# A change to a kernel

A Trainium2 kernel in raw Bass. Each change is traced through the code before it is run; then its result is given, and at the end why.

## The inputs

The reference program's inputs, by name, type and shape:

~~~text
L0_attn_hidden_states: float32 [1, 1024, 512]
L0_attn_qkv_w: float32 [12288, 512]
L0_attn_out_w: float32 [512, 4096]
L0_attn_gate_w: float32 [4096, 512]
L0_attn_norm_w: float32 [4096]
L0_ffn_w1: float32 [1376, 512]
L0_ffn_w3: float32 [1376, 512]
L0_ffn_w2: float32 [512, 1376]
L0_ffn_lora_A1: float32 [16, 512]
L0_ffn_lora_B1: float32 [1376, 16]
L0_ffn_lora_A3: float32 [16, 512]
L0_ffn_lora_B3: float32 [1376, 16]
L0_ffn_lora_A2: float32 [16, 1376]
L0_ffn_lora_B2: float32 [512, 16]
L1_attn_w_qkv: float32 [1536, 512]
L1_attn_q_ln_w: float32 [512]
L1_attn_q_ln_b: float32 [512]
L1_attn_k_ln_w: float32 [512]
L1_attn_k_ln_b: float32 [512]
L1_attn_w_out: float32 [512, 512]
L1_ffn_inter_w: float32 [512, 2048]
L1_ffn_inter_b: float32 [2048]
L1_ffn_output_w: float32 [2048, 512]
L1_ffn_output_b: float32 [512]
~~~

## The kernel

This version passes the check below. Parts that the changes do not touch are left out, as marked.

~~~python
import concourse.bass as bass
from concourse import mybir
from contextlib import ExitStack
F32 = mybir.dt.float32
F32R = mybir.dt.float32r
BF16 = mybir.dt.bfloat16
ALU = mybir.AluOpType
ACT = mybir.ActivationFunctionType
AX = mybir.AxisListType
P = 128
T = 1024
NT = T // P
D = 512
KT = D // P
BANK = 512
# ... lines 16 to 27 left out
LO = slice(32, 64)
LO_S = slice(64, 96)
# ... lines 30 to 42 left out
def take_wait(nc, top, step):
    if not isinstance(step, int):
        nc.gpsimd.tensor_tensor(top["tick"][:, :], top["neg_half"][:, 0:1], top["neg_half"][:, 1:2], ALU.mult)
class Sems:
# ... lines 47 to 49 left out
    def __call__(self, name):
        if name not in self._known:
            self._known[name] = self._nc.alloc_semaphore(name=f"{self._stage}_{name}")
        return self._known[name]
    def _clear(self):
        self._nc.clear_and_free_semaphores(list(self._known.values()))
        self._nc.all_engine_barrier()
def ln_vector(nc, dve, s, b, tiles, x_ready=None, after=None):
# ... lines 58 to 67 left out
    for i, t in enumerate(tiles):
# ... lines 69 to 75 left out
def ln_gpsimd(nc, pool, s, b, tiles, t):
    one, i = slice(t, t + 1), tiles.index(t)
# ... lines 78 to 86 left out
def ln_scalar(nc, act, s, b, tiles, after=None):
    for i in range(len(tiles) + 1):
# ... lines 89 to 95 left out
        if i >= 1:
            u = tiles[i - 1]
            act.wait_ge(s("ln_transposed"), i)
            nc.scalar.copy(b["xh_h"][:, :, u * P:(u + 1) * P], b["bank"](u).rearrange("p (k q) -> p k q", k=KT)
# ... lines 100 to 102 left out
def ln_tensor(nc, pe, s, b, tiles, some):
    for t in some:
        pe.wait_ge(s("ln_normed"), tiles.index(t) + 1)
        for k in range(KT):
            last = nc.tensor.transpose(b["bank"](t)[:, k * P:(k + 1) * P], b["xn"][:, tiles.index(t) % 2, k * P:(k + 1) * P],
                                       b["ident"][:, :])
# ... lines 109 to 127 left out
def stage_attention0(nc, top, a):
# ... lines 129 to 131 left out
    with ctx:
# ... lines 133 to 136 left out
        ps = ctx.enter_context(nc.psum_tensor("a0_ps", [P, 8, BANK], F32))
# ... lines 138 to 143 left out
        tt_h, tt_l = sb("tt_h", [P, 4, 2, BANK], F32R), sb("tt_l", [P, 4, 2, BANK], F32R)
# ... lines 145 to 158 left out
        part = sb("part", [P, 2, BANK])
# ... lines 160 to 168 left out
        ident = top["ident"]
# ... lines 170 to 173 left out
        halves = lambda ap: [ap[:, 0:BANK], ap[:, BANK:T]]
# ... lines 175 to 177 left out
        X1, X2 = slice(0, BANK), slice(BANK, T)
# ... lines 179 to 186 left out
        def qk_pair(g, j, last=False):
# ... lines 188 to 191 left out
        def _(sp):
# ... lines 193 to 205 left out
            for i, t in enumerate(TO):
                sp.dma_start(x[:, t, :], x_dram[t * P:(t + 1) * P, :]).then_inc(s(f"x_in{t}"), 16)
                if i == 0:
                    sp.dma_start(ident[:, :], top["ident_dram"]).then_inc(s("ident_in"), 16)
# ... lines 210 to 220 left out
            def step(g, j, first, last):
                if j == 0:
# ... lines 223 to 236 left out
                    for i in range(2):
                        if first and i == 1:
                            sp.wait_ge(s("wg0_split"), 1)
                        elif last:
                            sp.wait_ge(s("o_ready"), 4 * g - 1 + i)
                        elif not first:
# ... lines 243 to 282 left out
        def _(pool):
            nc.gpsimd.memset(top["neg_half"][:, :], -0.5).then_inc(s("pool_const"), 1)
            pool.wait_ge(s("pool_const"), 1)
            def both(to_h, to_l, src, done, hi, n):
# ... lines 287 to 304 left out
            def split_pair(g, i, plain_ahead=False):
# ... lines 306 to 309 left out
                elif not (isinstance(p, int) and p == 0):
                    pool.wait_ge(s("p7"), p)
                take_wait(nc, top, p)
                both(w_h[:, 0:A12], w_l[:, 0:A12], raw[:, 0:A12], "wx_ready", "wx_hi", p)
                if plain_ahead:
                    pool.wait_ge(s("plain_done"), 2)
                elif not (isinstance(p, int) and p == 0):
                    pool.wait_ge(s("p4"), p)
                take_wait(nc, top, p)
                both(w_h[:, A12:WP], w_l[:, A12:WP], raw[:, A12:WP], "wy_ready", "wy_hi", p)
            def split_v(g, k, loaded):
# ... lines 321 to 324 left out
                both(wv_h[:, k, :], wv_l[:, k, :], raw_s[:, k % 2, :], "wv_ready", "wv_hi", n - 2)
            def split_o(g, j, loaded):
                m = G4 * g + j
                pool.wait_ge(s(f"raw_s_in{j % 2}"), 16 * (loaded + (j % 2)))
                if not (isinstance(m, int) and m < 2):
                    pool.wait_ge(s("out_done"), 2 * m if isinstance(m, int) and m % 2 == 0 else 8 * g + 2 * (j - j % 2))
                take_wait(nc, top, m)
                both(o_h[:, j % 2, :], o_l[:, j % 2, :], raw_s[:, j % 2, :], "o_ready", "o_hi", m)
            ln_gpsimd(nc, pool, s, b, TO, TO[0])
            for k in (2, 3):
                pool.wait_ge(s(f"first_v_in{k}"), 16)
                both(wv_h[:, k, :], wv_l[:, k, :], first_v[k], "wv_ready", "wv_hi", k - 2)
# ... lines 337 to 340 left out
            both(o_h[:, 0, :], o_l[:, 0, :], raw_s[:, 1, :], "wg0_split", "wg0_hi", 0)
# ... lines 342 to 402 left out
        def _(act):
            def t_high(i):
                act.wait_ge(s("t_made"), i + 1)
                src = (qT, kT)[i % 2][:, :].rearrange("p (a k q) -> p a k q", a=4, k=2)
                nc.scalar.copy(tt_h[:, :, :, i * P:(i + 1) * P], src).then_inc(s("t_hi"), 1)
# ... lines 408 to 417 left out
            def q_and_k(p, n):
                act.wait_ge(s("p1"), p + 1)
                if not (isinstance(n, int) and n == 0):
                    act.wait_ge(s("scores_done"), n)
                    act.wait_ge(s("q_decayed"), n)
                nc.scalar.copy(U1_QK, C11).then_inc(s("e1"), 1)
# ... lines 424 to 429 left out
            def gates(p, n, one, two):
                act.wait_ge(s("p1"), p + 1)
                act.wait_ge(s("attn_done"), n)
                nc.scalar.copy(U1_G, C11).then_inc(s("e1"), 1)
# ... lines 434 to 437 left out
            def plain_gate(done, to):
                for i, bank in enumerate((C11, C12)):
                    act.wait_ge(s("plain_done"), done)
                    nc.scalar.activation(halves(to)[i], bank, ACT.Tanh, scale=0.5
# ... lines 442 to 445 left out
            def values(g):
                for i in range(4):
                    act.wait_ge(s("v_made"), 4 * g + 5 + i)
                    nc.scalar.activation(v_nat[:, 2 * i:2 * i + 2, :].rearrange("p a b -> p (a b)"),
                                         UNIT[i % 2], ACT.Silu).then_inc(s("v_ready"), 1)
            def step(g, j, first, last):
# ... lines 452 to 455 left out
                if j == 0 and not first:
                    values(g)
# ... lines 458 to 479 left out
        def _(dve):
# ... lines 481 to 488 left out
            def t_low(i):
                dve.wait_ge(s("t_hi"), i + 1)
                src = (qT, kT)[i % 2][:, :].rearrange("p (a k q) -> p a k q", a=4, k=2)
                to = slice(i * P, (i + 1) * P)
                nc.vector.tensor_tensor(tt_l[:, :, :, to], src, tt_h[:, :, :, to], ALU.subtract).then_inc(s("t_lo"), 1)
            def differences(t):
# ... lines 495 to 502 left out
                to = (qT, kT)[i % 2]
                t1, t2, t3, t4 = [to[:, 256 * n:256 * (n + 1)] for n in range(4)]
# ... lines 505 to 520 left out
            def sums(p, u1, sq_free):
                dve.wait_ge(s("e1"), p + 1)
                dve.wait_ge(s("p6"), p + 1)
                if not (isinstance(sq_free, int) and sq_free <= 0):
# ... lines 525 to 529 left out
            def more_sums(p, n, to22):
                dve.wait_ge(s("u3"), p + 1)
                dve.wait_ge(s("p5"), p + 1)
                if not (isinstance(n, int) and n == 0):
# ... lines 534 to 536 left out
            def last_sums(p, n, u1, to11, to12, to21):
# ... lines 538 to 541 left out
                if not (isinstance(n, int) and n == 0):
# ... lines 543 to 560 left out
            def add_square(n):
                dve.wait_ge(s("squared"), n)
                if not (isinstance(n, int) and n == 1):
                    dve.wait_ge(s("sq_added"), n - 1)
                nc.vector.tensor_tensor(sq_sum[:, :], sq_sum[:, :], sq, ALU.add).then_inc(s("sq_added"), 1)
            def gate_high(n, jp, pairs):
                nwcol = nw_half[:, n - 1:n] if isinstance(n, int) else nw_half[:, bass.ds(n - 1, 1)]
                dve.wait_ge(s("gated"), n)
                if jp % 2 == 0 and not (isinstance(pairs, int) and pairs == 0):
                    dve.wait_ge(s("out_done"), 4 * pairs)
                nc.vector.tensor_scalar(g_h[:, jp % 2, :], TH[jp][:, :], nwcol, None, ALU.mult).then_inc(s("g_hi"), 1)
            def gate_low(n, jp):
                nwcol = nw_half[:, n - 1:n] if isinstance(n, int) else nw_half[:, bass.ds(n - 1, 1)]
# ... lines 574 to 577 left out
            def add_out(pair, i, units=(UNIT[0], UNIT[1], UNIT[0], UNIT[1])):
                if i == 0 and not (isinstance(pair, int) and pair == 0):
# ... lines 580 to 661 left out
        def _(pe):
            def product(name):
                out, at = ps[:, BANKS[name], :], FACTOR[name]
                for k in range(2):
                    w = slice(at + k * P, at + (k + 1) * P)
# ... lines 667 to 689 left out
            def plain(a_h, a_l, at):
                for k in range(KT):
                    for half, out in enumerate((C11, C12)):
                        q, w = slice(half * BANK, (half + 1) * BANK), slice(at[k], at[k] + P)
# ... lines 694 to 697 left out
            def project_v(t, bank, parts=range(KT)):
                q = slice(t * P, (t + 1) * P)
# ... lines 700 to 703 left out
            def output_pair(pair, free):
                pe.wait_ge(s("g_ready"), 2 * pair + 2)
                pe.wait_ge(s("o_ready"), 2 * pair + 2)
                for i in range(4):
# ... lines 708 to 710 left out
                    for c in range(2):
                        t = slice((2 * i + c) * P, (2 * i + c + 1) * P)
                        out = UNIT[i % 2][:, c * BANK:(c + 1) * BANK]
# ... lines 714 to 722 left out
            def attend(n, jp):
# ... lines 724 to 726 left out
                for c in range(NC):
                    q = slice(c * P, (c + 1) * P)
# ... lines 729 to 733 left out
            def score(n, start):
                pe.wait_ge(s("k_ready"), n + 1)
                if not start:
                    pe.wait_ge(s("state_done"), n)
                for c in range(NC):
                    q = slice(c * P, (c + 1) * P)
                    last = nc.tensor.transpose(TU[:, q], kT[:, q], ident[:, :])
                last.then_inc(s("keys_turned"), 1)
                if not start:
                    pe.wait_ge(s("gated"), n)
                for c in range(NC):
                    q = slice(c * P, (c + 1) * P)
                    last = nc.tensor.matmul(SC[:, q], kT[:, q], qT[:, q], start=True, stop=True)
                last.then_inc(s("scores_done"), 1)
            def step(g, j, first, last):
# ... lines 749 to 754 left out
                elif j == 0:
                    free = after_out(8 * g - 4)
                elif j == 1 and not first:
                    free = after_out(8 * g)
                elif j == 3 and last:
# ... lines 760 to 790 left out
                score(n, start)
# ... lines 792 to 824 left out
            def last_out(t, h):
                q = slice(t * P, (t + 1) * P)
# ... lines 827 to 853 left out
def stage_ffn0(nc, top, a):
    w1_dram, w3_dram, w2_dram, lora_b2_dram = (a[n] for n in ("f0_w1", "f0_w3", "f0_w2", "f0_lora_b2"))
    ctx = ExitStack()
    with ctx:
# ... lines 858 to 860 left out
        ps = ctx.enter_context(nc.psum_tensor("f0_ps", [P, 8, BANK], F32))
# ... lines 862 to 876 left out
        silu = sb("silu", [P, 2, BANK])
        g = sb("g", [P, BANK])
# ... lines 879 to 884 left out
        half_of = lambda half: slice(half * BANK, (half + 1) * BANK)
        @block.sync
        def _(sp):
# ... lines 888 to 902 left out
        def _(pool):
# ... lines 904 to 926 left out
            def split_next(k):
                w = slice(k * D, (k + 1) * D)
# ... lines 929 to 955 left out
        def _(act):
# ... lines 957 to 971 left out
        def _(dve):
# ... lines 973 to 982 left out
            def product(f, half):
# ... lines 984 to 990 left out
                to = half_of(half)
                nc.vector.tensor_copy(g_h[:, f, to], g[:, :]).then_inc(s("g_hi"), 1)
                dve.wait_ge(s("g_hi"), n + 1)
                nc.vector.tensor_tensor(g_l[:, f, to], g[:, :], g_h[:, f, to], ALU.subtract).then_inc(s("g_split"), 1)
# ... lines 995 to 1004 left out
        def _(pe):
            def lowered(half):
# ... lines 1007 to 1009 left out
                for k in range(KT):
                    c = slice(k * LR, (k + 1) * LR)
                    last = mm3(nc, LOW[half], la_h[:, c], la_l[:, c], xh_h[:, k, q], xh_l[:, k, q], k == 0, k == KT - 1)
                last.then_inc(s("low_done"), 1)
            def hidden(w, f, half):
# ... lines 1015 to 1022 left out
                for k in range(KT):
                    c = slice(k * P, (k + 1) * P)
# ... lines 1025 to 1055 left out
            def out(f, i):
                q = slice(i * P, (i + 1) * P)
# ... lines 1058 to 1082 left out
        attn = attention1_heads(nc, top, ctx, a)
        attention1_out(nc, top, attn, a["a1_wout"], a["f1_w1"])
R = 8
PROJ = 6
QK = 2 * NT
TURNS = [(m, 8 * c + 4 * half, b) for c, half, m in ((0, 0, 7), (0, 1, 10), (1, 0, 14), (1, 1, 18)) for b in range(KT)]
TURNS = [(m + b // 2, first, b) for m, first, b in TURNS]
AFTER = 3 * NT - 2
PROJ_BANK = [m % PROJ if m < AFTER else m - AFTER for m in range(3 * NT)]
AUG = 16
MAXROW = 4
ROWS = AUG + 3 * DH1
BIG = 1e30
QUADS = H1 // 4
PAIRS = H1 // 2
STEPS = [(kt, kt * P, BANK - kt * P) for kt in range(4)]
STEPS += [(kt, max(BANK, kt * P), T - max(BANK, kt * P)) for kt in range(NT)]
NS = len(STEPS)
PIECES = [(4, 0, BANK, False), (0, 0, P, True), (5, 0, BANK, False), (4, 1, P, True),
          (6, 0, BANK, False), (1, 0, 2 * P, True), (7, 0, BANK, False), (5, 1, 2 * P, True),
          (3, 0, BANK, True), (2, 0, 3 * P, True), (7, 1, BANK, True), (6, 1, 3 * P, True)]
PIECES = [(h, *piece) for piece in PIECES for h in range(2)]
NP = len(PIECES)
AHEAD = 8
V_AT = {2 + 3 * i: (AFTER + i // KT, i % KT) for i in range(2 * KT)}
def units(m):
    return [u for u, (at, _, _) in enumerate(TURNS) if at == m]
def counted():
    at = {}
    def count(*item):
        at[item] = len(at)
    def pieces(p, k0, k1):
        for k in range(k0, k1 if p < PAIRS else k0):
            count(p, k)
    pieces(0, 0, NP)
    pieces(1, 0, 2)
    count("row", 0)
    pieces(1, 2, NP)
    pieces(2, 0, 2)
    count("row", 1)
    pieces(2, 2, AHEAD)
    for g in range(QUADS):
        p, q = 2 * g + 2, 2 * g + 3
        pieces(p, AHEAD, 16)
        if g:
            count("out", g - 1, 1)
        pieces(p, 16, NP)
        pieces(q, 0, 2)
        if p < PAIRS:
            count("row", p)
        pieces(q, 2, 8)
        count("out", g, 0)
        pieces(q, 8, NP)
        pieces(q + 1, 0, 2)
        if q < PAIRS:
            count("row", q)
        pieces(q + 1, 2, AHEAD)
    count("out", QUADS - 1, 1)
    return at
MAX_AT = counted()
def paced(g):
    if g == QUADS - 1:
        return [0] * 3 + [1] * 9 + [2] * 12
    items = list(MAX_AT)
    first = MAX_AT[(2 * g + 2, AHEAD)]
    last = MAX_AT[(2 * g + 4, AHEAD)] if g < QUADS - 2 else MAX_AT[("row", 2 * g + 3)] + 1
    worth = [PIECES[i[1]][3] + 70 if isinstance(i[0], int) else 350 for i in items[first:last]]
    length = sum(2 * n + 100 for _, _, n in STEPS) * 2
    upto, now = [], 0
    for _, _, n in STEPS:
        for _ in range(2):
            now += 2 * n + 100
            upto.append(sum(sum(worth[:i]) * length < now * sum(worth) for i in range(len(worth))))
    return upto
def attention1_heads(nc, top, outer, a):
    def on(name, shape, dt=F32):
        return outer.enter_context(nc.sbuf_tensor(f"a1_{name}", shape, dt))
    on_xh = [on(n, [P, T], F32R) for n in ("K3", "Q3", "K4", "Q4", "K5", "Q5")]
    pr = [on(f"pr{i}", [P, 4, BANK]) for i in (2, 0, 1)]
    on_raw = [on(n, [P, T], F32R) for n in ("K0", "Q0")]
    over_w = ExitStack()
    with over_w:
        w_h, w_l = [[top[f"a1_w_{n}"], over_w.enter_context(nc.sbuf_tensor(f"a1_w_{n}1", [P, KT * D], F32R))]
                    for n in "hl"]
    attn = outer.enter_context(nc.sbuf_tensor("a1_attn", [P, NT, D], F32))
    ctx = ExitStack()
    with ctx:
# ... lines 1170 to 1173 left out
        ps = ctx.enter_context(nc.psum_tensor("a1_ps", [P, 8, BANK], F32))
        S = [ps[:, 2 * i:2 * i + 2, :] for i in range(2)]
        M = [ps[:, 4 + i, :] for i in range(3)]
        O = ps[:, 7, :]
        V1 = DH1 + 1
        SETS, SLOTS = 6, 3
# ... lines 1180 to 1183 left out
        mask = sb("mask", [P, BANK])
        later = sb("later", [P, P])
        identb, laterb = sb("identb", [P, P], BF16), sb("laterb", [P, P], BF16)
# ... lines 1187 to 1189 left out
        mx2 = [sb(f"mx2_{i}", [P, 2, NT, 2]) for i in range(2)]
# ... lines 1191 to 1194 left out
        with early:
# ... lines 1196 to 1198 left out
            full = over("full", [P, 2, BANK])
            xn = over("xn", [P, 2, D])
        on_cl = [sb(n, [P, T], F32R) for n in ("K1", "Q1", "K2", "Q2")]
        osb = [sb(f"osb{i}", [P, BANK]) for i in range(2)]
        masked = sb("masked", [P, 3, BANK], BF16)
        KTs, QT = [(on_raw + on_cl + on_xh)[i::2] for i in range(2)]
# ... lines 1205 to 1207 left out
        ident = top["ident"]
        by_head = lambda ap: ap.rearrange("p (h d) -> p h d", h=H1)
        block = ctx.enter_context(nc.Block())
        def target(u, part):
            _, first, feature = TURNS[u]
            c, t = first // NT, first % NT
            return turned["qk"[c] + part][:, feature, t * P:t * P + BANK]
        def score_at(g, n, i):
            return 2 * NS * g + 2 * n + i
        def stack(queue, p, kind, heads=range(2)):
            tiles, parts = ((KTs, ("k_h", "k_l", "k_h")), (QT, ("q_h", "q_h", "q_l")))[kind]
            to, landed = tiles[p % SETS].bitcast(F32), s(f"stack_in{p % SETS}")
            if p < SETS:
                if kind:
                    queue.wait_ge(s("set_clear" if p < 3 else "late_clear"), p % 3 + 1)
                elif p == 0:
                    queue.wait_ge(qs("w_split"), 2 * KT)
                elif p < 3:
# ... lines 1226 to 1229 left out
            for h in heads:
                e, r = 2 * p + h, ROWS * h
                block, first = divmod(e * DH1, P)
                for n, part in enumerate(parts):
                    at = r + AUG + n * DH1
                    queue.dma_start(to[at:at + DH1, :], turned[part].bitcast(F32)[first:first + DH1, block, :]
                                    ).then_inc(landed, 16)
                if kind == 0:
                    queue.dma_start(to[r:r + 2, :], slopes[0].bitcast(F32)[2 * e:2 * e + 2, :]).then_inc(landed, 16)
                    if p < SETS:
                        queue.dma_start(to[r + 2:r + AUG, :], slopes[0].bitcast(F32)[KBASE:KBASE + AUG - 2, :]
                                        ).then_inc(landed, 16)
                else:
                    if p < SETS:
                        queue.dma_start(to[r:r + 2, :], slopes[1].bitcast(F32)[QBASE:QBASE + 2, :]).then_inc(landed, 16)
                    queue.dma_start(to[r + 2:r + 5, :], slopes[1].bitcast(F32)[3 * e:3 * e + 3, :]).then_inc(landed, 16)
        def stacked(p):
            return 320 + 256 * (p // SETS)
        @block.sync
        def _(sp):
            for c in (1, 2):
# ... lines 1251 to 1253 left out
                if c == 1:
# ... lines 1255 to 1258 left out
                    sp.dma_start(later[:, :], a["a1_later"]).then_inc(s("later_in"), 16)
            def stack_both(p):
                if p < PAIRS:
                    g, i = divmod(p - SETS, 2)
                    sp.wait_ge(s("score_made"), score_at(g, NS - 1, i) + 1)
                    for kind in range(2):
                        stack(sp, p, kind)
            def max_row(p):
                sp.wait_ge(s("max_taken"), MAX_AT[("row", p)] + 1)
                for h in range(2):
                    row = ROWS * h + MAXROW
                    sp.dma_start(QT[p % SETS][row:row + 1, :].bitcast(F32).rearrange("o (t q) -> o t q", t=NT),
                                 crow[p % 2][NT * h:NT * h + NT, :].bitcast(F32)).then_inc(s(f"max_in{p % SETS}"), 16)
# ... lines 1272 to 1282 left out
            for g in range(QUADS - 1):
# ... lines 1284 to 1290 left out
        def _(pool):
            def split(c, tiles=range(KT)):
                pool.wait_ge(qs("raw_in"), 16 * c)
                for k in tiles:
                    w = slice(k * D, (k + 1) * D)
# ... lines 1296 to 1299 left out
            def moments(m):
                r = slice(m % R, m % R + 1)
# ... lines 1302 to 1335 left out
            for i in range(3, SETS):
                nc.gpsimd.memset(QT[i].bitcast(F32)[:, :], 0.0).then_inc(s("late_clear"), 1)
            for g in range(QUADS):
# ... lines 1339 to 1342 left out
        def _(act):
            ln_scalar(nc, act, qs, b, A1_LATE)
            def high(u):
                _, first, feature = TURNS[u]
# ... lines 1347 to 1353 left out
            def exp(g, n, i):
                at = score_at(g, n, i)
                act.wait_ge(s("score_made"), at + 1)
                if NS * g + n >= SLOTS:
                    act.wait_ge(s("values_done"), NS * g + n - SLOTS + 1)
                width = STEPS[n][2]
                skip = max(0, 2 * P - width)
                nc.scalar.activation(pr[n % SLOTS][:, 2 * i:2 * i + 2, 0:width], S[at % 2][:, :, skip:skip + width],
                                     ACT.Exp, scale=0.25).then_inc(s("score_taken"), 1)
            def take_output(g, half):
                act.wait_ge(s("values_done"), NS * g + (4, NS)[half])
                if g:
                    act.wait_ge(s("max_made"), MAX_AT[("out", g - 1, half)] + 1)
                nc.scalar.copy(osb[half][:, :], O).then_inc(s("o_taken"), 1)
            for m in range(3 * NT):
                for u in units(m):
                    high(u)
                if m < QK:
                    r = m % R
                    act.wait_ge(qs("sh"), m + 1)
                    nc.scalar.activation(cl[:, r, :], cl[:, r, :], ACT.Identity, bias=sh[:, r:r + 1],
                                         scale=rs[:, r:r + 1]).then_inc(qs("normed"), 1)
            stack(act, 0, 0, (1,))
            stack(act, 1, 0)
            stack(act, 2, 0)
            nc.scalar.copy(identb[:, :], ident[:, :]).then_inc(s("later_ready"), 1)
            act.wait_ge(s("later_in"), 16)
            nc.scalar.copy(laterb[:, :], later[:, :]).then_inc(s("later_ready"), 1)
            act.wait_ge(qs("proj_done"), 3 * NT)
            act.wait_ge(qs("turned_lo"), 16)
            for g in range(QUADS):
                for n in range(NS):
                    exp(g, n, 0)
                    exp(g, n, 1)
                    if n == 0 and g:
                        take_output(g - 1, 1)
                    if n == 4:
                        take_output(g, 0)
            take_output(QUADS - 1, 1)
        @block.vector
        def _(dve):
            nc.vector.memset(v1[:, :, :, DH1:DH1 + 1], 1.0).then_inc(qs("ones"), 1)
            for i in range(2):
                nc.vector.memset(mx2[i][:, :, :, :], BIG).then_inc(s("mx2_clear"), 1)
            ln_vector(nc, dve, qs, b, A1_LATE)
            def whole(u):
                _, first, feature = TURNS[u]
                c = first // NT
                dve.wait_ge(qs("turned_hi"), u + 1)
# ... lines 1403 to 1411 left out
            def clear(i):
                nc.vector.memset(QT[i].bitcast(F32)[:, :], 0.0).then_inc(s("set_clear"), 1)
            for m in range(AFTER):
                r = m % R
                if m < QK:
# ... lines 1417 to 1419 left out
                    if m >= R:
                        dve.wait_ge(qs("turned"), sum(first < m - R + 1 for _, first, _ in TURNS))
# ... lines 1422 to 1424 left out
                    nc.vector.bn_stats(st[:, r, :], cl[:, r, :]).then_inc(qs("st"), 1)
                    dve.wait_ge(qs("st"), m + 1)
                    nc.vector.bn_aggr(mv[:, r, :], st[:, r, :]).then_inc(qs("stats"), 1)
                else:
                    take_v(m)
                for u in units(m):
                    whole(u)
                if m == QK - 1:
                    dve.wait_ge(qs("w_split"), 2 * KT)
                    clear(0)
                if m == QK:
                    dve.wait_ge(qs("turned"), 12)
                    clear(1)
            dve.wait_ge(qs("turned"), 16)
            clear(2)
            dve.wait_ge(qs("full"), 16)
            nc.vector.memset(O, 0.0).then_inc(s("o_clear"), 1)
            dve.wait_ge(s("mx2_clear"), 2)
            def maximum(p, k):
                at = MAX_AT[(p, k)]
                h, t, c, width, diagonal = PIECES[k]
                dve.wait_ge(s("max_made"), at + 1)
                if k == 0 and p >= 2:
                    dve.wait_ge(s("combined"), p - 1)
                if k == 0 and p == 0:
                    dve.wait_ge(s("mask_in"), 16)
                to = mx2[p % 2][:, h, t, c:c + 1]
                if diagonal:
                    nc.vector.tensor_tensor_reduce(
                        out=masked[:, at % 3, 0:width], in0=M[at % 3][:, 0:width], in1=mask[:, BANK - width:],
                        scale=-1.0, scalar=BIG, op0=ALU.add, op1=ALU.min, accum_out=to).then_inc(s("max_taken"), 1)
                else:
                    nc.vector.tensor_reduce(to, M[at % 3][:, 0:width], AX.X, ALU.max, negate=True
                                            ).then_inc(s("max_taken"), 1)
                if k == NP - 1:
                    dve.wait_ge(s("max_taken"), at + 1)
                    nc.vector.tensor_tensor(mx[p % 2][:, :].rearrange("p (h t) -> p h t", h=2), mx2[p % 2][:, :, :, 0],
                                            mx2[p % 2][:, :, :, 1], ALU.min).then_inc(s("combined"), 1)
            def max_row(p):
                at = MAX_AT[("row", p)]
                dve.wait_ge(s("max_made"), at + 1)
                if p >= 2:
                    dve.wait_ge(s(f"max_in{(p - 2) % SETS}"), 32 * ((p - 2) // SETS + 1))
                nc.vector.tensor_copy(crow[p % 2][:, :], M[at % 3][0:2 * NT, 0:P]).then_inc(s("max_taken"), 1)
            def output(g, half):
                at = MAX_AT[("out", g, half)]
                dve.wait_ge(s("max_made"), at + 1)
                rows = M[at % 3].rearrange("p (t h d) -> p t h d", t=4, h=4)
                if g or half:
                    dve.wait_ge(s("max_taken"), MAX_AT[("out", g, 0) if half else ("out", g - 1, 1)] + 1)
                nc.vector.reciprocal(rsum[:, :, :, :], rows[:, :, :, DH1:V1]).then_inc(s("rsum_ready"), 1)
                dve.wait_ge(s("rsum_ready"), 2 * g + half + 1)
                to = attn[:, 4 * half:4 * half + 4, 4 * g * DH1:4 * (g + 1) * DH1]
                nc.vector.tensor_tensor(to.rearrange("p t (h d) -> p t h d", h=4), rows[:, :, :, 0:DH1],
                                        rsum[:, :, :, :].to_broadcast([P, 4, 4, DH1]), ALU.mult
                                        ).then_inc(s("max_taken"), 1)
            def pieces(p, k0, k1):
                for k in range(k0, k1 if p < PAIRS else k0):
                    maximum(p, k)
            for k in range(NP):
                maximum(0, k)
                if k in V_AT and V_AT[k][1] == KT - 1:
                    take_v(V_AT[k][0])
            assert max(V_AT) < NP
            pieces(1, 0, 2)
            max_row(0)
            pieces(1, 2, NP)
            pieces(2, 0, 2)
            max_row(1)
            pieces(2, 2, AHEAD)
            for g in range(QUADS):
                p, q = 2 * g + 2, 2 * g + 3
                pieces(p, AHEAD, 16)
                if g:
                    output(g - 1, 1)
                pieces(p, 16, NP)
                pieces(q, 0, 2)
                if p < PAIRS:
                    max_row(p)
                pieces(q, 2, 8)
                output(g, 0)
                pieces(q, 8, NP)
                pieces(q + 1, 0, 2)
                if q < PAIRS:
                    max_row(q)
                pieces(q + 1, 2, AHEAD)
            output(QUADS - 1, 1)
        @block.tensor
        def _(pe):
            def part(m, k):
                c, t, w = m // NT, slice((m % NT) * P, (m % NT + 1) * P), slice(k * D, (k + 1) * D)
                last = mm3(nc, ps[:, PROJ_BANK[m], :], xh_h[:, k, t], xh_l[:, k, t], w_h[c % 2][:, w], w_l[c % 2][:, w],
                           k == 0, k == KT - 1)
                if k == KT - 1:
                    last.then_inc(qs("proj_done"), 1)
            def turn(u):
                _, first, feature = TURNS[u]
                pe.wait_ge(qs("normed"), first + 4)
                if u >= 2:
                    pe.wait_ge(qs("full"), u - 1)
                for i in range(4):
                    last = nc.tensor.transpose(ps[:, PROJ + u % 2, i * P:(i + 1) * P],
                                               cl[:, (first + i) % R, feature * P:(feature + 1) * P],
                                               top["ident"][:, :])
                last.then_inc(qs("turned"), 1)
            def max_bank(at):
                if at >= 3:
                    pe.wait_ge(s("max_taken"), at - 2)
                return M[at % 3]
            def score(g, n, i):
                p = 2 * g + i
                if n == 0:
                    pe.wait_ge(s(f"max_in{p % SETS}"), 32 * (p // SETS + 1))
                at = score_at(g, n, i)
                if at >= 2:
                    pe.wait_ge(s("score_taken"), at - 1)
                out = S[at % 2]
                kt, q0, width = STEPS[n]
                w = max(width, 2 * P)
                steepest = g == 0
                for h in range(2):
                    rows = slice(ROWS * h, ROWS * (h + 1))
                    last = nc.tensor.matmul(out[:, h, 0:w], KTs[p % SETS][rows, kt * P:(kt + 1) * P],
                                            QT[p % SETS][rows, q0 + width - w:q0 + width], start=True,
                                            stop=not (steepest and kt * P == q0))
                if steepest and kt * P == q0:
                    if n == 0:
                        pe.wait_ge(s("later_ready"), 2)
                    for h in range(2):
                        last = nc.tensor.matmul(out[:, h, w - width:w - width + P], identb[:, :], laterb[:, :],
                                                start=False, stop=True)
                last.then_inc(s("score_made"), 1)
            def piece(p, k):
                at = MAX_AT[(p, k)]
                if k == 0:
                    pe.wait_ge(s(f"stack_in{p % SETS}"), stacked(p))
                out = max_bank(at)
                h, t, c, width, _ = PIECES[k]
                rows = slice(ROWS * h, ROWS * (h + 1))
                w = max(width, 2 * P)
                nc.tensor.matmul(out[:, 0:w], QT[p % SETS][rows, t * P:(t + 1) * P],
                                 KTs[p % SETS][rows, c * BANK:c * BANK + w], start=True, stop=True
                                 ).then_inc(s("max_made"), 1)
            def max_row(p):
                at = MAX_AT[("row", p)]
                pe.wait_ge(s("combined"), p + 1)
                out = max_bank(at)
                nc.tensor.transpose(out[0:2 * NT, 0:P], mx[p % 2][:, :], ident[:, :]).then_inc(s("max_made"), 1)
            def output(g, half):
                at = MAX_AT[("out", g, half)]
                pe.wait_ge(s("o_taken"), 2 * g + half + 1)
                out = max_bank(at)
                for t in range(4):
                    last = nc.tensor.transpose(out[:, t * P:(t + 1) * P], osb[half][:, t * P:(t + 1) * P], ident[:, :])
                last.then_inc(s("max_made"), 1)
            def values(g, n, part):
                kt, q0, width = STEPS[n]
                whole = kt == 0 or width == P
                if part == 0:
                    pe.wait_ge(s("score_taken"), score_at(g, n, 1) + 1)
                    if n < 4 or n >= 8:
                        pe.wait_ge(s("selected"), 16 * g + 2 * (n if n < 4 else n - 4) + 2)
                    if n == 4:
                        pe.wait_ge(s("o_taken"), 2 * g + 1)
                    elif n == 0 and g:
                        pe.wait_ge(s("o_taken"), 2 * g)
                    elif n == 0:
                        pe.wait_ge(s("o_clear"), 1)
                elif whole:
                    return
                q = slice(0, width) if whole else slice(part * width // 2, (part + 1) * width // 2)
                at = BANK - width
                for j in range(4):
                    last = nc.tensor.matmul(O[32 * j:32 * j + V1, at + q.start:at + q.stop], v1[:, kt, 4 * g + j, :],
                                            pr[n % SLOTS][:, j, q], start=kt == 0, stop=width == P,
                                            tile_position=(0, 32 * j))
                if part or whole:
                    last.then_inc(s("values_done"), 1)
            def pieces(p, k0, k1):
                for k in range(k0, k1 if p < PAIRS else k0):
                    piece(p, k)
                    yield
            def maxima(g):
                p, q = 2 * g + 2, 2 * g + 3
                yield from pieces(p, AHEAD, 16)
                if g:
                    yield output(g - 1, 1)
                yield from pieces(p, 16, NP)
                yield from pieces(q, 0, 2)
                if p < PAIRS:
                    yield max_row(p)
                yield from pieces(q, 2, 8)
                yield output(g, 0)
                yield from pieces(q, 8, NP)
                yield from pieces(q + 1, 0, 2)
                if q < PAIRS:
                    yield max_row(q)
                yield from pieces(q + 1, 2, AHEAD)
            for m in range(AFTER):
                if 2 <= m < 2 + len(A1_LATE):
                    ln_tensor(nc, pe, qs, b, A1_LATE, (A1_LATE[m - 2],))
                if m in A1_LATE:
                    pe.wait_ge(qs("ln_lo"), A1_LATE.index(m) + 1)
                if m >= NT:
                    pe.wait_ge(qs("w_split"), KT * (m // NT))
                if m >= PROJ:
                    pe.wait_ge(qs("clipped"), m - PROJ + 1)
                between = units(m)
                for k in range(KT):
                    part(m, k)
                    if k % 2:
                        for u in between[k // 2:k // 2 + 1]:
                            turn(u)
            pe.wait_ge(qs("full"), 16)
            pe.wait_ge(qs("clipped"), AFTER - 2)
            for k in range(NP):
                piece(0, k)
                if k in V_AT:
                    part(*V_AT[k])
            piece(1, 0)
            piece(1, 1)
            max_row(0)
            for k in range(2, NP):
                piece(1, k)
            piece(2, 0)
            piece(2, 1)
            max_row(1)
            for k in range(2, AHEAD):
                piece(2, k)
            pe.wait_ge(qs("clipped"), 3 * NT)
            pe.wait_ge(qs("ones"), 1)
            for g in range(QUADS):
                made, strand = 0, maxima(g)
                for u, upto in enumerate(paced(g)):
                    n, i = u // 2, u % 2
                    score(g, n, i)
                    for _ in range((upto - made + 1) // 2):
                        next(strand)
                    before = (u - 3) // 2
                    if before >= 0:
                        values(g, before, (u - 3) % 2)
                    elif g:
                        values(g - 1, NS + before, (u - 3) % 2)
                    for _ in range((upto - made) // 2):
                        next(strand)
                    made = upto
                assert next(strand, "over") == "over"
            values(QUADS - 1, NS - 2, 1)
            for i in range(2):
                values(QUADS - 1, NS - 1, i)
            output(QUADS - 1, 1)
    return attn
def f1_split(nc, pool, s, top, n, first):
    i = n % 2
    split_hi(nc.gpsimd, top["f1_w_h"][:, i, :], top["f1_raw"][:, i, :]).then_inc(s("w_hi"), 1)
    pool.wait_ge(s("w_hi"), n - first + 1)
    nc.gpsimd.tensor_tensor(top["f1_w_l"][:, i, :], top["f1_raw"][:, i, :], top["f1_w_h"][:, i, :], ALU.subtract
                            ).then_inc(s("w_split"), 1)
def attention1_out(nc, top, attn, w_dram, w1_dram):
    ctx = ExitStack()
    with ctx:
        def sb(name, shape, dt=F32):
            return ctx.enter_context(nc.sbuf_tensor(f"a1o_{name}", shape, dt))
        s = Sems(nc, ctx, "a1o")
        ps = ctx.enter_context(nc.psum_tensor("a1o_ps", [P, 8, BANK], F32))
        t_h, t_l = sb("t_h", [P, KT, T], F32R), sb("t_l", [P, KT, T], F32R)
        raw = sb("raw", [P, KT * D])
        w_h, w_l = sb("w_h", [P, KT * D], F32R), sb("w_l", [P, KT * D], F32R)
# ... lines 1693 to 1696 left out
        bank = lambda t: ps[:, t, :].rearrange("p (k q) -> p k q", k=KT)
        @block.sync
        def _(sp):
            for k in range(KT):
                w = slice(k * D, (k + 1) * D)
# ... lines 1702 to 1705 left out
        def _(pool):
            for k in range(KT):
                w = slice(k * D, (k + 1) * D)
# ... lines 1709 to 1718 left out
        def _(act):
            for t in range(NT):
                act.wait_ge(s("turned"), t + 1)
                nc.scalar.copy(t_h[:, :, t * P:(t + 1) * P], bank(t)).then_inc(s("hi"), 1)
            ln_scalar(nc, act, s2, b, F1_EARLY)
        @block.vector
        def _(dve):
# ... lines 1726 to 1735 left out
        def _(pe):
            for t in range(NT):
                for k in range(KT):
                    last = nc.tensor.transpose(ps[:, t, k * P:(k + 1) * P], attn[:, t, k * P:(k + 1) * P],
                                               top["ident"][:, :])
                last.then_inc(s("turned"), 1)
            def part(t, k):
                q, w = slice(t * P, (t + 1) * P), slice(k * D, (k + 1) * D)
# ... lines 1744 to 1756 left out
def stage_ffn1(nc, top, a, out_dram):
    w1_dram, w2_dram, b1_dram, b2_dram = (a[n] for n in ("f1_w1", "f1_w2", "f1_b1", "f1_b2"))
    ctx = ExitStack()
    with ctx:
# ... lines 1761 to 1763 left out
        ps = ctx.enter_context(nc.psum_tensor("f1_ps", [P, 8, BANK], F32))
# ... lines 1765 to 1770 left out
        h = sb("h", [P, 2, BANK])
# ... lines 1772 to 1777 left out
        half_of = lambda half: slice(half * BANK, (half + 1) * BANK)
        @block.sync
        def _(sp):
# ... lines 1781 to 1792 left out
        def _(pool):
            def split(n):
# ... lines 1795 to 1797 left out
                elif n >= NF1 + 2:
# ... lines 1799 to 1811 left out
        def _(act):
# ... lines 1813 to 1823 left out
        def _(dve):
            ln_vector(nc, dve, s, b, F1_LATE)
            for f in range(NF1):
                for half in range(2):
                    n, to = 2 * f + half, half_of(half)
                    dve.wait_ge(s("h_ready"), n + 1)
                    nc.vector.tensor_copy(h_h[:, f, to], h[:, half, :]).then_inc(s("h_hi"), 1)
                    dve.wait_ge(s("h_hi"), n + 1)
                    nc.vector.tensor_tensor(h_l[:, f, to], h[:, half, :], h_h[:, f, to], ALU.subtract
# ... lines 1833 to 1838 left out
        def _(pe):
            def hidden(f, half):
# ... lines 1841 to 1845 left out
                for k in range(KT):
                    c = slice(k * P, (k + 1) * P)
# ... lines 1848 to 1857 left out
            for f in range(NF1):
# ... lines 1859 to 1861 left out
                for t in range(NT):
                    if f == 0 and t >= 4:
                        pe.wait_ge(s("h_ready"), 2 * NF1 - 7 + t)
                    q = slice(t * P, (t + 1) * P)
# ... lines 1866 to 1871 left out
def program(nc, a, out):
    ctx = ExitStack()
    with ctx:
        def sb(name, shape, dt=F32):
            return ctx.enter_context(nc.sbuf_tensor(name, shape, dt))
        top = {
            "x": sb("x", [P, NT, D]), "ident": sb("ident", [P, P]),
# ... lines 1879 to 1923 left out
def alibi():
# ... lines 1925 to 1929 left out
    rows = lambda *r: np.repeat(np.stack(r, axis=1).reshape(-1, 1), T, axis=1)
# ... lines 1931 to 1933 left out
    kslope = np.concatenate([rows(-4 * hi, -4 * lo), base[:2 * H1]])
    qslope = np.concatenate([rows(4 * hi, 4 * lo, 0 * hi), tile[None], tile[None], base[3:3 + H1 - 2]])
    n = np.arange(P)
    mask = np.zeros((P, BANK), np.float32)
    mask[:, BANK - P:] = np.where(n[None, :] > n[:, None], -BIG, 0.0)
    return {"a1_slopes": np.stack([kslope, qslope]).astype(np.float32), "a1_mask": mask,
            "a1_later": np.where(n[:, None] > n[None, :], -BIG, 0.0).astype(np.float32)}
def arrange(inputs):
    import numpy as np
    f = {k: np.asarray(v) for k, v in inputs.items()}
# ... lines 1944 to 1951 left out
    for g in range(NG):
        for j, i in enumerate((0, 1, 3, 5)):
# ... lines 1954 to 1957 left out
    def stacked(w, rows, first=0):
        out = np.zeros((rows, w.shape[1]), np.float32)
        for at in (0, 32, 64):
# ... lines 1961 to 1993 left out
def kernel(**inputs):
    import numpy as np
    import concourse.bacc as bacc
    from concourse.bass_utils import run_bass_kernel_spmd
    nc = bacc.Bacc("TRN2", target_bir_lowering=False, num_devices=1)
    arrays, args = {}, {}
    for name, value in arrange(inputs).items():
# ... lines 2001 to 2006 left out
~~~

## The check

Each version is built for the chip and then run in the instruction-level simulator with its race detector on. The run must end, and the outputs must be finite and agree with the reference within bounds. A version can fail by a data race, a semaphore race, a deadlock, NaN or inf, wrong values, a read of memory that it has not written, or a refusal by the build. The simulator fills memory that was never written with NaN and refuses most reads of bytes that still belong to an earlier tile.

## Change 1, to the kernel above

~~~diff
--- before.py
+++ after.py
@@ -1101,10 +1101,10 @@
 PIECES = [(4, 0, BANK, False), (0, 0, P, True), (5, 0, BANK, False), (4, 1, P, True),
           (6, 0, BANK, False), (1, 0, 2 * P, True), (7, 0, BANK, False), (5, 1, 2 * P, True),
           (3, 0, BANK, True), (2, 0, 3 * P, True), (7, 1, BANK, True), (6, 1, 3 * P, True)]
-PIECES = [(h, *piece) for piece in PIECES for h in range(2)]
+PIECES = [(h, *piece) for piece in PIECES for h in ((range(2),) if piece[2] <= 2 * P else ((0,), (1,)))]
 NP = len(PIECES)
-AHEAD = 8
-V_AT = {2 + 3 * i: (AFTER + i // KT, i % KT) for i in range(2 * KT)}
+AHEAD, MIDDLE, BEHIND = 6, 12, 6
+V_AT = {2 + 5 * i // 2: (AFTER + i // KT, i % KT) for i in range(2 * KT)}
 def units(m):
     return [u for u, (at, _, _) in enumerate(TURNS) if at == m]
 def counted():
@@ -1123,16 +1123,16 @@
     pieces(2, 2, AHEAD)
     for g in range(QUADS):
         p, q = 2 * g + 2, 2 * g + 3
-        pieces(p, AHEAD, 16)
+        pieces(p, AHEAD, MIDDLE)
         if g:
             count("out", g - 1, 1)
-        pieces(p, 16, NP)
+        pieces(p, MIDDLE, NP)
         pieces(q, 0, 2)
         if p < PAIRS:
             count("row", p)
-        pieces(q, 2, 8)
+        pieces(q, 2, BEHIND)
         count("out", g, 0)
-        pieces(q, 8, NP)
+        pieces(q, BEHIND, NP)
         pieces(q + 1, 0, 2)
         if q < PAIRS:
             count("row", q)
@@ -1146,7 +1146,7 @@
     items = list(MAX_AT)
     first = MAX_AT[(2 * g + 2, AHEAD)]
     last = MAX_AT[(2 * g + 4, AHEAD)] if g < QUADS - 2 else MAX_AT[("row", 2 * g + 3)] + 1
-    worth = [PIECES[i[1]][3] + 70 if isinstance(i[0], int) else 350 for i in items[first:last]]
+    worth = [len(PIECES[i[1]][0]) * PIECES[i[1]][3] + 70 if isinstance(i[0], int) else 350 for i in items[first:last]]
     length = sum(2 * n + 100 for _, _, n in STEPS) * 2
     upto, now = [], 0
     for _, _, n in STEPS:
@@ -1373,12 +1373,12 @@
                     act.wait_ge(qs("sh"), m + 1)
                     nc.scalar.activation(cl[:, r, :], cl[:, r, :], ACT.Identity, bias=sh[:, r:r + 1],
                                          scale=rs[:, r:r + 1]).then_inc(qs("normed"), 1)
+            nc.scalar.copy(identb[:, :], ident[:, :]).then_inc(s("later_ready"), 1)
+            act.wait_ge(s("later_in"), 16)
+            nc.scalar.copy(laterb[:, :], later[:, :]).then_inc(s("later_ready"), 1)
             stack(act, 0, 0, (1,))
             stack(act, 1, 0)
             stack(act, 2, 0)
-            nc.scalar.copy(identb[:, :], ident[:, :]).then_inc(s("later_ready"), 1)
-            act.wait_ge(s("later_in"), 16)
-            nc.scalar.copy(laterb[:, :], later[:, :]).then_inc(s("later_ready"), 1)
             act.wait_ge(qs("proj_done"), 3 * NT)
             act.wait_ge(qs("turned_lo"), 16)
             for g in range(QUADS):
@@ -1442,14 +1442,18 @@
             dve.wait_ge(s("mx2_clear"), 2)
             def maximum(p, k):
                 at = MAX_AT[(p, k)]
-                h, t, c, width, diagonal = PIECES[k]
+                heads, t, c, width, diagonal = PIECES[k]
                 dve.wait_ge(s("max_made"), at + 1)
                 if k == 0 and p >= 2:
                     dve.wait_ge(s("combined"), p - 1)
                 if k == 0 and p == 0:
                     dve.wait_ge(s("mask_in"), 16)
-                to = mx2[p % 2][:, h, t, c:c + 1]
-                if diagonal:
+                to = mx2[p % 2][:, heads[0], t, c:c + 1]
+                if len(heads) == 2:
+                    both = M[at % 3].rearrange("p (h q) -> p h q", h=2)
+                    nc.vector.tensor_reduce(mx2[p % 2][:, :, t, c], both[:, :, 0:width], AX.X, ALU.max, negate=True
+                                            ).then_inc(s("max_taken"), 1)
+                elif diagonal:
                     nc.vector.tensor_tensor_reduce(
                         out=masked[:, at % 3, 0:width], in0=M[at % 3][:, 0:width], in1=mask[:, BANK - width:],
                         scale=-1.0, scalar=BIG, op0=ALU.add, op1=ALU.min, accum_out=to).then_inc(s("max_taken"), 1)
@@ -1494,16 +1498,16 @@
             pieces(2, 2, AHEAD)
             for g in range(QUADS):
                 p, q = 2 * g + 2, 2 * g + 3
-                pieces(p, AHEAD, 16)
+                pieces(p, AHEAD, MIDDLE)
                 if g:
                     output(g - 1, 1)
-                pieces(p, 16, NP)
+                pieces(p, MIDDLE, NP)
                 pieces(q, 0, 2)
                 if p < PAIRS:
                     max_row(p)
-                pieces(q, 2, 8)
+                pieces(q, 2, BEHIND)
                 output(g, 0)
-                pieces(q, 8, NP)
+                pieces(q, BEHIND, NP)
                 pieces(q + 1, 0, 2)
                 if q < PAIRS:
                     max_row(q)
@@ -1559,12 +1563,19 @@
                 if k == 0:
                     pe.wait_ge(s(f"stack_in{p % SETS}"), stacked(p))
                 out = max_bank(at)
-                h, t, c, width, _ = PIECES[k]
-                rows = slice(ROWS * h, ROWS * (h + 1))
+                heads, t, c, width, _ = PIECES[k]
                 w = max(width, 2 * P)
-                nc.tensor.matmul(out[:, 0:w], QT[p % SETS][rows, t * P:(t + 1) * P],
-                                 KTs[p % SETS][rows, c * BANK:c * BANK + w], start=True, stop=True
-                                 ).then_inc(s("max_made"), 1)
+                for i, h in enumerate(heads):
+                    rows = slice(ROWS * h, ROWS * (h + 1))
+                    last = nc.tensor.matmul(out[:, i * w:(i + 1) * w], QT[p % SETS][rows, t * P:(t + 1) * P],
+                                            KTs[p % SETS][rows, c * BANK:c * BANK + w], start=True,
+                                            stop=len(heads) == 1)
+                    if len(heads) == 2:
+                        if (p, i) == (0, 0):
+                            pe.wait_ge(s("later_ready"), 2)
+                        last = nc.tensor.matmul(out[:, i * w + width - P:i * w + width], laterb[:, :], identb[:, :],
+                                                start=False, stop=True)
+                last.then_inc(s("max_made"), 1)
             def max_row(p):
                 at = MAX_AT[("row", p)]
                 pe.wait_ge(s("combined"), p + 1)
@@ -1606,16 +1617,16 @@
                     yield
             def maxima(g):
                 p, q = 2 * g + 2, 2 * g + 3
-                yield from pieces(p, AHEAD, 16)
+                yield from pieces(p, AHEAD, MIDDLE)
                 if g:
                     yield output(g - 1, 1)
-                yield from pieces(p, 16, NP)
+                yield from pieces(p, MIDDLE, NP)
                 yield from pieces(q, 0, 2)
                 if p < PAIRS:
                     yield max_row(p)
-                yield from pieces(q, 2, 8)
+                yield from pieces(q, 2, BEHIND)
                 yield output(g, 0)
-                yield from pieces(q, 8, NP)
+                yield from pieces(q, BEHIND, NP)
                 yield from pieces(q + 1, 0, 2)
                 if q < PAIRS:
                     yield max_row(q)
~~~

### Trace

1. The hunks in order:
- `PIECES` groups the two heads of every piece of width at most 2P. `AHEAD, MIDDLE, BEHIND` become 6, 12, 6 and `V_AT` moves.
- `counted()` uses the new cuts.
- `paced()` weighs a piece by its head count.
- On ACT, the `identb` and `laterb` copies move ahead of three `stack` calls.
- On DVE, `maximum` gets a two-head `tensor_reduce` from `M[at % 3]` into `mx2`.
- The DVE main loop uses the new cuts.
- On PE, `piece` issues up to four matmuls into one bank, with a mask matmul from `laterb`/`identb`.
- `maxima` uses the new cuts.

2. Piece list. Widths P and 2P occur for t=0, 4, 1, 5, giving four merged pieces; eight others give 16 single ones, so NP=20. Merged indices are 2, 5, 8, 11. Index 12 starts the t=3 diagonal piece and 18, 19 are t=6, c=1. All of k=0..19 are walked: 0..6, 6..12, 12..20 for p and 0..2, 2..6, 6..20 for q. The next pair gets 0..2 and 2..6. `counted`, DVE and `maxima` list the same order. The prologues use 2, AHEAD and NP in all three.

3. `V_AT`: does any part fall outside or collide? Keys `2 + 5*i//2` for i=0..7 are 2, 4, 7, 9, 12, 14, 17, 19: eight distinct keys, max 19 < 20. `(22,3)` sits at k=9 and `(23,3)` at k=19. DVE calls `take_v(22)` after `maximum(0,9)`, and PE issues `part(22,3)` right after `piece(0,9)`, which needs only `max_taken` >= 7. At 19 it is the same pattern. No cycle arises.

4. Mask orientation. `a1_later` is -BIG where row > column. The new matmul has `laterb` stationary, so it adds `laterb.T @ identb`, which is -BIG where column > row. In `piece` rows are queries (QT stationary) and columns are keys. Column > row is a future key, which is what `a1_mask` masks. Columns: with w=256 and width=128 the mask goes to i*256+0..128; for t=1, width=256, it goes to i*256+128..256, which are keys 128..255 against queries 128..255. For t=4 and 5, c=1 starts at key 512, so the same offsets hold. The unread columns 128..256 of narrow pieces stay out of the reduce through `0:width`.

5. Written bits. Head 0 starts with `start=True` on columns 0:256, the mask adds there, then head 1 starts with `start=True` on 256:512. The Trainium skill's PSUM page says that such a start clears the bits of the whole bank but not its data. Is a partial sum of head 0 still to be added to after that? No: its mask matmul is issued before head 1's start, and matmuls complete in program order. Head 1's mask then finds its own columns set. The `stop` values close each group on the mask matmul.

6. Row tiles. `ROWS = AUG + 3 * DH1`, with `PAIRS = H1 // 2` and a pair of heads stacked in P rows, makes head 0 use partitions 0..63 and head 1 use 64..127. Both write one bank, where they formerly had separate banks. The skill warns that different row tiles writing one bank at once collide. Between the two stands the K=128 mask matmul, which uses every row group; it cannot run beside head 0's matmul as a disjoint row tile, nor can head 1's beside it. Thus no two disjoint row tiles are neighbours. After head 1's mask, `piece` of the next slot goes to another bank. This remains the most exposed access.

7. The reduce. `M[at % 3]` [P,512] becomes [P,2,256], cut to [P,2,width]; over X it gives [P,2], matching `mx2[p % 2][:, :, t, c]`. Negated max equals the former min of negated values. One PSUM input with an SBUF fp32 output is legal. Every read column was written. -BIG rounded to bf16 stays finite, zero products stay zero, and each row retains its diagonal key. The combine after k=19 waits on `max_taken` >= at+1, covering all twenty writes. `masked[:, at % 3]` reuse stays guarded, since `max_made` for at implies `max_taken` >= at-2.

8. Mask readiness. `piece(0,2)`, i=0 waits `later_ready` >= 2 before its mask matmul, and later pieces follow on the same PE queue. ACT increments twice: after `identb` and after `laterb`, the latter behind `later_in` 16. Can ACT now hang there while someone needs its stacks? SP issues the `later` DMA in the c == 1 turn of its first loop, ahead of its own stack work. The lines before it are left out, but they precede ACT's stacks in the old order too, and `stack_in0` already needed SP. `identb` and `laterb` are made with `sb` before `with early:`; `on_cl`, `osb` and `masked` are the ones allocated after it. Whether they lie over something older is in left-out allocations; the mask and `later` DMAs already land in neighbouring tiles early.

9. Pacing. Does PE meet `output` before it has issued what ACT needs? Costs by u accumulate 1124, 2248, 3116, 3984, ... 8168 (u=9), 9292, 10416 (u=11), total 20832. The new weights for a middle g: six of 582 = 3492, out 350, 4144, 1164, row 350, 1816, then out(g,0). Its prefix is 11316 of 22632, exactly one half. `output(g-1,1)` needs now > 3214, so it falls at u=3; `values(g-1,11)` is issued at u=1, with `width == P` making it whole, and scores 0 and 1 are out. `output(g,0)` is strictly past one half, so u=12; ACT needs score u=9 and `values(g,3,0)`, issued at u=9. For g=0 the prefix is 10966 of 22282, giving u=11. For g=6 the total is 19652, giving u=3 and a later point for the second. The last g has two items and the fixed list ends in 2. Final `upto` equals the item count, so the strand assertion holds.

10. Bank and row traffic. `max_bank` still waits `max_taken` >= at-2 once per slot, before the first of the four matmuls, and only the last matmul increments `max_made`. Thus DVE sees one count per slot, with the whole bank finished. SP's printed `max_row` takes its count from `MAX_AT`, so it follows the new numbering. Its left-out lines around 1272 to 1290 cannot be read.

11. Weighing: counts, masks, bits and waits all agree in the printed code. The riskiest new access is both heads in one bank, closed by the full-array mask matmul between them and by `max_bank`. Left-out allocation and SP lines leave a small doubt. The forecast is a pass.

Verdict before the run: it passes the check (chance of passing: 85 in 100).

### Result

The version failed with a data race.

~~~text
PsumBankConflict: PSUM bank conflict (core 0): PE WRITE(a1_ps) and the earlier PE WRITE(a1_ps) both use PSUM bank 6, partitions 0-31, and nothing orders them: the earlier instruction is PE instruction #6080 and engine PE is only synchronized with PE instructions through #6053. PSUM collision: two Tensor Engine matmuls from different row tiles (stationary operands at SBUF partitions 0 and 64, tiling mode 64x128) write the same PSUM bank quadrant (partitions 0-127 and 0-127) without ordering. The PE array runs different row tiles of one tiling mode concurrently; on trn2 this is NRT error 1004 (PSUM_COLLISION) at 4 or more fp32 columns per matmul and silently wrong sums at 1-2 columns.
Prior Instruction I-9503 :  PE Matmult out=[dt.float32@a1_ps_set+3072:[[4096, 128], [1, 256]]] in=[dt.float32r@a1_K0_set:[[1024, 64], [1, 256]], dt.float32r@a1_Q0_set:[[1024, 64], [1, 128]]] start_tensor_calc=True stop_tensor_calc=False tile_size=(64, 128) tile_position=(0, 0) 
Current Instruction I-9506 :  PE Matmult out=[dt.float32@a1_ps_set+3328:[[4096, 128], [1, 256]]] in=[dt.float32r@a1_K0_set+65536:[[1024, 64], [1, 256]], dt.float32r@a1_Q0_set+65536:[[1024, 64], [1, 128]]] start_tensor_calc=True stop_tensor_calc=False tile_size=(64, 128) tile_position=(64, 0) 
~~~

## Trying a fix

The message names two PE writes to bank 6. I-9503 is head 0's matmul at offset 3072 = 6 * 512, and I-9506 is head 1's at 3328, 256 columns on. `KTs`/`QT` set 0 and `M[2]` place both in `piece(0, 2)`, the first merged slot. The new loop `for i, h in enumerate(heads)` sets it off: the stationary rows start at partitions 0 and 64, yet both outputs share one bank. Step 6 saw this and took the full-array mask matmul between them as a barrier. That matmul only stands in queue order; PE has synchronized through #6053, while head 0's write is #6080. A repair needs a completion wait before head 1. Counting head 0's mask matmul covers both earlier writes and keeps the merged bank. No other printed loop pairs row tiles in one bank.

~~~diff
--- before.py
+++ after.py
@@ -1567,4 +1567,7 @@
                 w = max(width, 2 * P)
                 for i, h in enumerate(heads):
+                    if i == 1:
+                        pe.wait_ge(s("head_made"), p * sum(len(x[0]) == 2 for x in PIECES)
+                                   + sum(len(x[0]) == 2 for x in PIECES[:k + 1]))
                     rows = slice(ROWS * h, ROWS * (h + 1))
                     last = nc.tensor.matmul(out[:, i * w:(i + 1) * w], QT[p % SETS][rows, t * P:(t + 1) * P],
@@ -1576,4 +1579,6 @@
                         last = nc.tensor.matmul(out[:, i * w + width - P:i * w + width], laterb[:, :], identb[:, :],
                                                 start=False, stop=True)
+                        if i == 0:
+                            last.then_inc(s("head_made"), 1)
                 last.then_inc(s("max_made"), 1)
             def max_row(p):
~~~

Head 1 now starts after head 0's mask matmul has completed, and matmuls complete in order. Pairs and pieces are issued in ascending order, so the wait counts are 4 * p + 1 to 4 * p + 4; each increment is already issued before its wait, which excludes a cycle. One more semaphore is needed. Head 0's group closes on only part of its columns, as in `score`. A later fault may have been hidden, yet a pass is likely. Chance of passing: 84 in 100.

The patched version passed the check.

The pass confirms that the added completion wait satisfies the checker and that nothing else fails behind the first fault; the patched version was not run on a chip. The patch cures the reported fault and keeps the merged slots. It gives up any overlap of head 1's first matmul with head 0's mask matmul in each merged slot. Whether counting head 0's own matmul would suffice was not tried. The try's sentence that a repair needs a completion wait is too wide; a bank for each head, as in `score`, would need none between them.

## Why change 1 failed

The deciding rule is that matmuls from different row tiles of one tiling mode may not write one bank quadrant without ordering between them. The message states it, and the Trainium skill's PSUM page leaves that synchronization to software.

Before the change each head had its own slot. Successive slots use different banks of `M`, and a bank is reused only after the `max_taken` wait in `max_bank`. `score` also uses both row tiles, but `out[:, h, 0:w]` gives each head its own bank.

Chip harm is unclear. Neighbouring row tiles would collide, but whether the full-array matmul between them already keeps them apart there was not tested.

The trace in hindsight. Step 6 found the exact place and closed it wrongly: "it cannot run beside head 0's matmul as a disjoint row tile, nor can head 1's beside it". It took a K=128 matmul in between as ordering, which the checker does not accept.

Listing the waits inside the loop would have shown the gap. The only one there, `later_ready` for `(p, i) == (0, 0)`, is on ACT's copies. The patched version adds the missing one for `i == 1`.

Step 5 leaned on matmuls completing in program order. That holds for the written bits, but the Trainium skill's TensorE page also has row tiles starting about 4 ns apart, so it does not exclude simultaneous bank access.

Step 11 repeated the closure by calling the mask matmul the one that closes the risk. The piece order, mask orientation and pacing sums of steps 2, 4 and 9 hold on a recount, except that step 9's g=6 figures rest on a value of `QUADS` that is not printed.

To carry over. When a change puts matmuls from different row tiles of one tiling mode into one PSUM bank quadrant, look for a semaphore wait that covers the earlier one, or give each row tile its own bank. Neither disjoint columns nor a full-array matmul between them satisfied this checker.
